# Stage boundary rework: head-stack prefetch spread over the last groups, and the completion waits for the xn and q/k parts stores carried into the attention stage

A Trainium2 kernel in raw Bass, reviewed for correctness before it was run.

## The reference

~~~python
import numpy as np
import jax
import jax.numpy as jnp
def _softmax(x, axis=-1):
    return jax.nn.softmax(x, axis=axis)
def _gelu(x):
    return jax.nn.gelu(x, approximate=True)
def _silu(x):
    return jax.nn.silu(x)
def _sigmoid(x):
    return jax.nn.sigmoid(x)
def _layernorm(x, axis=-1, eps=1e-05):
    m = jnp.mean(x, axis=axis, keepdims=True)
    v = jnp.var(x, axis=axis, keepdims=True)
    return (x - m) / jnp.sqrt(v + eps)
def _scatter_add(tgt, idx, src, axis=0):
    return tgt.at[idx].add(src)
def _segment_sum(src, seg, n):
    return jax.ops.segment_sum(src, seg, n)
kernel_name = 'mk_prb_d1_jaxref_r4_aa847f'
def setup_inputs(seed: int=0):
    np.random.seed(seed)
    _w = jnp.asarray
    def _L0_attn_setup():
        import jax, jax.numpy as jnp
        import numpy as np
        import math
        THETA = 500.0
        SCALE = 1.0
        NUM_HEADS = 16
        def apply_rope(t, theta=THETA, scale=SCALE):
            D = t.shape[-1]
            L = t.shape[-2]
            half = D // 2
            freqs = 1.0 / theta ** (jnp.arange(half, dtype=jnp.float32) / half)
            angles = scale * jnp.arange(L, dtype=jnp.float32)[:, None] * freqs[None, :]
            cos = jnp.cos(angles)
            sin = jnp.sin(angles)
            t1, t2 = (t[..., :half], t[..., half:])
            return jnp.concatenate([t1 * cos - t2 * sin, t1 * sin + t2 * cos], axis=-1)
        key = jax.random.key(seed)
        k1, k2, k3 = jax.random.split(key, 3)
        B, L, Dm = (2, 1024, 256)
        x = jax.random.normal(k1, (B, L, Dm), dtype=jnp.float32)
        w_qkv = jax.random.normal(k2, (Dm, 3 * Dm), dtype=jnp.float32) * (1.0 / math.sqrt(Dm))
        b_qkv = jnp.zeros((3 * Dm,), dtype=jnp.float32)
        w_out = jax.random.normal(k3, (Dm, Dm), dtype=jnp.float32) * (1.0 / math.sqrt(Dm))
        b_out = jnp.zeros((Dm,), dtype=jnp.float32)
        return {'x': x, 'w_qkv': w_qkv, 'b_qkv': b_qkv, 'w_out': w_out, 'b_out': b_out}
    _L0_attn_in = _L0_attn_setup()
    def _L0_ffn_setup():
        import jax, jax.numpy as jnp
        import numpy as np
        B, S, D, T = (4, 1024, 256, 8)
        key = jax.random.key(seed)
        k1, k2, k3, k4 = jax.random.split(key, 4)
        x = jax.random.normal(k1, (B, S, D), dtype=jnp.float32)
        tile_sigs = jax.random.normal(k2, (T, D), dtype=jnp.float32)
        bound = 1.0 / np.sqrt(D)
        W = jax.random.uniform(k3, (T, D, D), minval=-bound, maxval=bound, dtype=jnp.float32)
        b = jax.random.uniform(k4, (T, D), minval=-bound, maxval=bound, dtype=jnp.float32)
        return {'x': x, 'tile_sigs': tile_sigs, 'W': W, 'b': b}
    _L0_ffn_in = _L0_ffn_setup()
    _d = {'L0_attn_x': _L0_attn_in['x'], 'L0_attn_w_qkv': _L0_attn_in['w_qkv'], 'L0_attn_b_qkv': _L0_attn_in['b_qkv'], 'L0_attn_w_out': _L0_attn_in['w_out'], 'L0_attn_b_out': _L0_attn_in['b_out'], 'L0_ffn_tile_sigs': _L0_ffn_in['tile_sigs'], 'L0_ffn_W': _L0_ffn_in['W'], 'L0_ffn_b': _L0_ffn_in['b']}
    _x0 = _d['L0_attn_x']
    _d['L0_attn_x'] = jax.random.normal(jax.random.fold_in(jax.random.key(seed), 1), (2, 2048, 256), dtype=_x0.dtype)
    del _x0
    return _d
def reference(L0_attn_x, L0_attn_w_qkv, L0_attn_b_qkv, L0_attn_w_out, L0_attn_b_out, L0_ffn_tile_sigs, L0_ffn_W, L0_ffn_b):
    def _L0_attn_ref(x, w_qkv, b_qkv, w_out, b_out):
        import jax, jax.numpy as jnp
        import numpy as np
        import math
        THETA = 500.0
        SCALE = 1.0
        NUM_HEADS = 16
        def apply_rope(t, theta=THETA, scale=SCALE):
            D = t.shape[-1]
            L = t.shape[-2]
            half = D // 2
            freqs = 1.0 / theta ** (jnp.arange(half, dtype=jnp.float32) / half)
            angles = scale * jnp.arange(L, dtype=jnp.float32)[:, None] * freqs[None, :]
            cos = jnp.cos(angles)
            sin = jnp.sin(angles)
            t1, t2 = (t[..., :half], t[..., half:])
            return jnp.concatenate([t1 * cos - t2 * sin, t1 * sin + t2 * cos], axis=-1)
        B, L, Dm = x.shape
        H = NUM_HEADS
        Dh = Dm // H
        qkv = x @ w_qkv + b_qkv
        qkv = qkv.reshape(B, L, 3, H, Dh)
        qkv = jnp.swapaxes(qkv, 1, 3)
        q, k, v = (qkv[:, :, 0], qkv[:, :, 1], qkv[:, :, 2])
        q = apply_rope(q)
        k = apply_rope(k)
        scale = 1.0 / math.sqrt(Dh)
        w = jnp.einsum('bhqd,bhkd->bhqk', q, k * scale)
        w = jax.nn.softmax(w, axis=-1)
        o = jnp.einsum('bhqk,bhkd->bhqd', w, v)
        o = jnp.swapaxes(o, 1, 2).reshape(B, L, H * Dh)
        return o @ w_out + b_out
    def _L0_ffn_ref(x, tile_sigs, W, b):
        import jax, jax.numpy as jnp
        import numpy as np
        B, S, D, T = (4, 1024, 256, 8)
        scores = jnp.einsum('bsd,td->bst', x, jnp.sign(tile_sigs))
        idx = jnp.argmax(scores, axis=-1)
        all_out = jnp.einsum('bsd,tde->bste', x, W) + b[None, None]
        out = jnp.take_along_axis(all_out, idx[:, :, None, None], axis=2)
        return out[:, :, 0, :]
    x = L0_attn_x
    xn = _layernorm(x, axis=-1)
    x = x + _L0_attn_ref(xn, L0_attn_w_qkv, L0_attn_b_qkv, L0_attn_w_out, L0_attn_b_out) + _L0_ffn_ref(xn, L0_ffn_tile_sigs, L0_ffn_W, L0_ffn_b)
    return x
_drawn_inputs = setup_inputs
def setup_inputs(seed=0):
    import zlib
    import numpy as np
    out = dict(_drawn_inputs(seed))
    spreads = {'L0_attn_b_qkv': (0.0, 0.1), 'L0_attn_b_out': (0.0, 0.1)}
    factors = {}
    for name, (base, spread) in spreads.items():
        noise = np.random.default_rng([zlib.crc32(name.encode()), seed]).standard_normal(out[name].shape)
        drawn = base * np.exp(spread * noise) if base else spread * noise
        out[name] = jnp.asarray(drawn.astype(out[name].dtype))
    for name, factor in factors.items():
        out[name] = (out[name] * factor).astype(out[name].dtype)
    return out
~~~

## The kernel before

This version passed the check below.

Parts that the change does not touch are left out, as marked.

~~~python
from contextlib import ExitStack
import numpy as np
import concourse.bass as bass
from concourse import mybir
ALU = mybir.AluOpType
ACT = mybir.ActivationFunctionType
F32 = mybir.dt.float32
BF16 = mybir.dt.bfloat16
I32 = mybir.dt.int32
AX_X = mybir.AxisListType.X
P = 128
B, L, D = 2, 2048, 256
H = 16
DH = D // H
T = 8
THETA = 500.0
EPS = 1e-5
TOKENS = B * L
TILES = TOKENS // P
KD = D // P
GROUP = 512
GT = GROUP // P
GROUPS = L // GROUP
MB = 2 * KD
PARTS = 3
SLOTS = B * H
KT = L // P
QC = L // 512
HEAD_BUFS = 4
WIDE = 3
LEAD = 5
P_BUFS = 3
RS = 6 * DH
PAIRS = ((0, 0), (0, 1), (0, 2), (1, 0), (1, 1), (2, 0))
RA = RS + PARTS
LOG_P = P.bit_length() - 1
VW = 32
NT = TILES + T
FFN_TILES = (2, 2, 1, 1)
BODY_TILES = sum(FFN_TILES)
def build_tables():
    half = DH // 2
    freqs = (1.0 / np.float32(THETA) ** (np.arange(half, dtype=np.float32) / np.float32(half))).astype(np.float32)
    angles = np.arange(L, dtype=np.float32)[None, :] * freqs[:, None]
    cos, sin = np.cos(angles), np.sin(angles)
    heads = P // DH
    rope = np.stack([np.tile(np.concatenate([cos, cos]), (heads, 1)), np.tile(np.concatenate([-sin, sin]), (heads, 1))]).astype(np.float32)
    ident = np.eye(P, dtype=np.float32)
    swap = np.zeros((P, P), np.float32)
    for m in range(P):
        head, d = divmod(m, DH)
        swap[head * DH + (d + half) % DH, m] = 1.0
    pick = np.zeros((P, QC, DH + 1), np.float32)
    for c in range(QC):
        for d in range(DH + 1):
            pick[VW * c + d, c, d] = 1.0
    rank = np.arange(T, 0, -1, dtype=np.float32)[None, :]
    p = np.arange(P, dtype=np.float32)[:, None]
    before = (p < p.T).astype(np.float32)
    upto = np.tril(np.ones((T, T), np.float32)).reshape(1, -1).repeat(P, 0)
    tile_row = (P * np.arange(NT, dtype=np.float32))[None, :].repeat(P, 0)
    dispatch = np.concatenate([before, upto, tile_row, p], 1)
    token_id = (np.arange(P)[:, None] + P * np.arange(TILES)[None, :]).astype(np.int32)
    return rope, ident, swap, pick.reshape(P, -1), rank, dispatch, token_id
def routed_attention_kernel(nc, x, w_qkv, b_qkv, w_out, b_out, sigs_t, ffn_w, ffn_b,
                            bqk_cols, rope, ident, swap, pick, rank, dispatch, token_id, out):
    parts_dram = nc.dram_tensor("qk_parts", (PARTS, 2 * D, TOKENS), BF16, kind="Internal").ap()
    xn_dram = nc.dram_tensor("xn", (TOKENS, D), F32, kind="Internal").ap()
    id_dram = nc.dram_tensor("token_of_row", (NT * P, 1), I32, kind="Internal").ap()
    y_dram = nc.dram_tensor("ffn_sorted", (NT * P, D), F32, kind="Internal").ap()
    with ExitStack() as top:
        def keep(name, shape, dt=F32):
            return top.enter_context(nc.sbuf_tensor(name, shape, dt))
        v_sb = keep("v_sb", [P, TILES, D])
        q_st = [keep(f"q_st{i}", [P, L], BF16) for i in range(HEAD_BUFS)]
        k_st = [keep(f"k_st{i}", [P, L], BF16) for i in range(HEAD_BUFS)]
        stack_in = [top.enter_context(nc.semaphore(f"stack_in{i}")) for i in range(HEAD_BUFS)]
        onehot = keep("onehot", [P, TILES + 1, T], BF16)
        ident_sb = keep("ident_sb", [P, P])
        pick_sb = keep("pick_sb", [P, QC * (DH + 1)])
        wout_sb = keep("wout_sb", [P, KD, D])
        bout_row = keep("bout_row", [P, D])
        dispatch_sb = keep("dispatch_sb", [P, P + T * T + NT + 1])
        id_sb = keep("id_sb", [P, TILES], I32)
        ident_bf = keep("ident_bf", [P, P], BF16)
        stage_a(nc, x, w_qkv, b_qkv, w_out, b_out, sigs_t, bqk_cols, rope, ident, swap, pick, rank, dispatch, token_id,
                parts_dram, xn_dram, v_sb, onehot, ident_sb, ident_bf, pick_sb, wout_sb, bout_row, dispatch_sb, id_sb,
                q_st, k_st, stack_in)
        ffn_sb = keep("ffn_sb", [P, TILES, D])
        o_sb = keep("o_sb", [P, KT, SLOTS * DH])
        stage_b(nc, ffn_w, ffn_b, parts_dram, xn_dram, id_dram, y_dram, v_sb, ffn_sb, o_sb, onehot, ident_sb, ident_bf,
                pick_sb, dispatch_sb, id_sb, q_st, k_st, stack_in)
        stage_c(nc, x, out, o_sb, ffn_sb, ident_sb, wout_sb, bout_row)
def load_stacks(sp, parts_dram, q_st, k_st, signal, row, cols):
    for r, (qa, ka) in enumerate(PAIRS):
        sp.dma_start(q_st[r * DH:(r + 1) * DH, :], parts_dram[qa, bass.ds(row, DH), cols]).then_inc(signal, 16)
        sp.dma_start(k_st[r * DH:(r + 1) * DH, :], parts_dram[ka, bass.ds(row + D, DH), cols]).then_inc(signal, 16)
def stage_a(nc, x, w_qkv, b_qkv, w_out, b_out, sigs_t, bqk_cols, rope, ident, swap, pick, rank, dispatch, token_id,
            parts_dram, xn_dram, v_sb, onehot, ident_sb, ident_bf, pick_sb, wout_sb, bout_row, dispatch_sb, id_sb,
            q_st, k_st, stack_in):
    BODY = 2 * MB
    BODIES = B * GROUPS // 2
    LATE = 2 * (B - 1) + 5
    DRAIN = 4
    VN = D + T
    with ExitStack() as ctx:
        def sb(name, shape, dt=F32):
            return ctx.enter_context(nc.sbuf_tensor(name, shape, dt))
        def sem(name):
            return ctx.enter_context(nc.semaphore(name))
        wqk_sb = sb("wqk_sb", [P, KD, 2 * D])
        wvs_sb = sb("wvs_sb", [P, KD, VN])
        sig_sb = sb("sig_sb", [P, KD, T])
        sneg = sb("sneg", [P, KD, T])
        spos = sb("spos", [P, KD, T])
        swap_sb = sb("swap_sb", [P, P])
        cos_sb = sb("cos_sb", [P, TOKENS])
        sin_sb = sb("sin_sb", [P, TOKENS])
        bqk_raw = sb("bqk_raw", [P, MB])
        bqk = sb("bqk", [P, MB])
        bv_row = sb("bv_row", [P, D])
        rank_row = sb("rank_row", [P, T])
        eps_col = sb("eps_col", [P, 1])
        x_sb = [sb(f"x_sb{i}", [P, GT, D]) for i in range(2)]
# ... lines 125 to 136 left out
        qcos = [sb(f"qcos{i}", [P, GROUP]) for i in range(2)]
        qsin = [sb(f"qsin{i}", [P, GROUP]) for i in range(2)]
        roped = [sb(f"roped{i}", [P, GROUP]) for i in range(2)]
        rest = [sb(f"rest{i}", [P, GROUP]) for i in range(4)]
        parts = [sb(f"parts{i}", [P, PARTS, MB, GROUP], BF16) for i in range(2)]
        xt_ps = [ctx.enter_context(nc.psum_tensor(f"xt_ps{k}", [P, GROUP], F32)) for k in range(KD)]
        qk_ps = [ctx.enter_context(nc.psum_tensor(f"qk_ps{k}", [P, GROUP], F32)) for k in range(2)]
        sw_ps = [ctx.enter_context(nc.psum_tensor(f"sw_ps{k}", [P, GROUP], F32)) for k in range(2)]
        v_ps = [ctx.enter_context(nc.psum_tensor(f"v_ps{k}", [P, 512], F32)) for k in range(2)]
        norm_in = sem("norm_in")
        weights_in = sem("weights_in")
        small_in = sem("small_in")
        tables_in = sem("tables_in")
        late_in = sem("late_in")
        x_in = [sem(f"x_in{i}") for i in range(2)]
        consts_done = sem("consts_done")
        signs_done = sem("signs_done")
        stats_done = sem("stats_done")
        moments_done = sem("moments_done")
        std_done = sem("std_done")
        rstd_done = sem("rstd_done")
        xn_done = sem("xn_done")
        xt_mm = sem("xt_mm")
        xt_done = sem("xt_done")
        xn_out = [sem(f"xn_out{i}") for i in range(2)]
        qk_mm = sem("qk_mm")
        qk_done = sem("qk_done")
        v_mm = sem("v_mm")
        v_done = sem("v_done")
        gate_step = sem("gate_step")
        swap_mm = sem("swap_mm")
        qk_seen = sem("qk_seen")
        qcos_done = sem("qcos_done")
        qsin_done = sem("qsin_done")
        roped_done = sem("roped_done")
        hi_done = sem("hi_done")
        rest_done = sem("rest_done")
        mid_done = sem("mid_done")
        lo_done = sem("lo_done")
        parts_out = [sem(f"parts_out{i}") for i in range(2)]
        x_view = x.rearrange("b (g t p) d -> (b g) p t d", t=GT, p=P)
        xn_view = xn_dram.rearrange("(g t p) d -> g p t d", t=GT, p=P)
        block = ctx.enter_context(nc.Block())
        def exists(i, s):
            return not isinstance(i, int) or 0 <= i * BODY + s < BODIES * BODY
        def later(G, n):
            return not isinstance(G, int) or G >= n
        def group_exists(i, s):
            return exists(i, s // MB * MB)
        def group(i, s):
            return i * 2 + s // MB
        def bodies(engine, step):
            for s in range(BODY):
                step(0, s)
            with engine.Fori(1, BODIES - 1) as i:
                for s in range(BODY):
                    step(i, s)
            for s in range(BODY + DRAIN):
                step(BODIES - 1, s)
        def rows(view, G):
            return view[bass.ds(G, 1)].rearrange("a p t d -> (a p) t d")
        @block.sync
        def _(sp):
            def const(to, of, signal):
                sp.dma_start(to, of).then_inc(signal, 16)
            def load_x(i, s):
                G, g = group(i, s), s // MB % 2
                if later(G, 2):
                    sp.wait_ge(xn_done, G - 1)
                sp.dma_start(x_sb[g][:], rows(x_view, G)).then_inc(x_in[g], 16)
            def step(i, s):
                if s % MB or not exists(i, s):
                    return
                G, g = group(i, s), s // MB % 2
                if group_exists(i, s + 2 * MB):
                    load_x(i, s + 2 * MB)
                if isinstance(G, int) and G == B * GROUPS - 1:
                    for k in range(2):
                        sp.wait_ge(parts_out[k], 16 * PARTS * GROUPS // 2)
                    for h in range(HEAD_BUFS):
                        load_stacks(sp, parts_dram, q_st[h], k_st[h], stack_in[h], h * DH, slice(0, L))
                sp.wait_ge(xn_done, G + 1)
                sp.dma_start(rows(xn_view, G), xn_sb[g][:]).then_inc(xn_out[g], 16)
                sp.wait_ge(lo_done, (G + 1) * MB + 4)
                for a in range(PARTS):
                    sp.dma_start(parts_dram[a].rearrange("(m p) n -> p m n", p=P)[:, :, bass.ds(G * GROUP, GROUP)],
                                 parts[g][:, a]).then_inc(parts_out[g], 16)
            load_x(0, 0)
            const(ident_sb[:], ident, norm_in)
            const(wqk_sb[:], w_qkv[:, 0:2 * D].rearrange("(k p) n -> p k n", p=P), weights_in)
            load_x(0, MB)
            const(cos_sb[:, 0:L], rope[0], tables_in)
            bodies(sp, step)
            for g in range(2):
                sp.wait_ge(xn_out[g], 16 * BODIES)
                sp.wait_ge(parts_out[g], 16 * PARTS * BODIES)
        @block.scalar
        def _(act):
            act.dma_start(bqk_raw[:], bqk_cols).then_inc(small_in, 16)
            act.dma_start(sig_sb[:], sigs_t.rearrange("(k p) t -> p k t", p=P)).then_inc(small_in, 16)
            act.dma_start(wvs_sb[:, :, 0:D], w_qkv[:, 2 * D:3 * D].rearrange("(k p) n -> p k n", p=P)).then_inc(small_in, 16)
            act.dma_start(swap_sb[:], swap).then_inc(small_in, 16)
            act.dma_start(bv_row[:], b_qkv[2 * D:3 * D].partition_broadcast(P)).then_inc(small_in, 16)
            act.dma_start(rank_row[:], rank[0, :].partition_broadcast(P)).then_inc(small_in, 16)
            act.dma_start(sin_sb[:, 0:L], rope[1]).then_inc(tables_in, 16)
            act.wait_ge(consts_done, 1)
            def std_dev(i, s):
                act.wait_ge(moments_done, group(i, s) + 1)
                nc.scalar.activation(std[:], moments[:, :, 1], ACT.Sqrt, bias=eps_col[:]).then_inc(std_done, 1)
            def copy_xt(i, s):
                G, g = group(i, s), s // MB % 2
                act.wait_ge(xt_mm, G + 1)
                if later(G, 2):
                    act.wait_ge(v_mm, (G - 1) * GT)
                for k in range(KD):
                    last = nc.scalar.copy(xt_sb[g][:, k, :], xt_ps[k][:])
                last.then_inc(xt_done, 1)
            def add_bias(i, s):
                n, m = i * BODY + s, s % MB
                act.wait_ge(qk_mm, n + 1)
                act.wait_ge(swap_mm, n + 1)
                act.wait_ge(qcos_done, n + 1)
                nc.scalar.activation(qk_sb[s % 2][:], qk_ps[s % 2][:], ACT.Identity, bias=bqk[:, m:m + 1],
                                     scale=1.0 if m < KD else float(DH) ** -0.5).then_inc(qk_done, 1)
            def hi_part(i, s):
                G, g, m = group(i, s), s // MB % 2, s % MB
                act.wait_ge(roped_done, i * BODY + s + 3)
                if m == 0 and later(G, 2):
                    act.wait_ge(parts_out[g], (i + s // BODY) * 16 * PARTS)
                nc.scalar.copy(parts[g][:, 0, m, :], roped[s % 2][:]).then_inc(hi_done, 1)
            def mid_part(i, s):
# ... lines 268 to 270 left out
            def step(i, s):
# ... lines 272 to 275 left out
                if exists(i, s - 3):
                    mid_part(i, s - 3)
                if s % MB == 1 and group_exists(i, s + MB):
                    std_dev(i, s + MB)
                if s % MB == 3 and group_exists(i, s + MB):
                    copy_xt(i, s + MB)
            std_dev(0, 0)
# ... lines 283 to 286 left out
        def _(pool):
# ... lines 288 to 292 left out
            pool.dma_start(wout_sb[:], w_out.rearrange("(k p) n -> p k n", p=P)).then_inc(late_in, 16)
            pool.dma_start(pick_sb[:], pick).then_inc(late_in, 16)
            pool.dma_start(bout_row[:], b_out.partition_broadcast(P)).then_inc(late_in, 16)
            pool.dma_start(dispatch_sb[:], dispatch).then_inc(late_in, 16)
            pool.dma_start(id_sb[:], token_id).then_inc(late_in, 16)
            pool.wait_ge(tables_in, 32)
            def cos_product(i, s):
                n, G = i * BODY + s, group(i, s)
                if s == 0 and not isinstance(i, int):
                    pool.wait_ge(late_in, 16 * LATE)
                pool.wait_ge(qk_done, n + 1)
# ... lines 304 to 320 left out
        def _(dve):
# ... lines 322 to 338 left out
            def norm_rest(i, s):
# ... lines 340 to 343 left out
                if later(G, 2):
                    dve.wait_ge(xt_mm, G - 1)
                    dve.wait_ge(xn_out[g], (i + s // BODY) * 16)
                for t in range(GT):
                    last = nc.vector.tensor_scalar(xn_sb[g][:, t, :], x_sb[g][:, t, :], moments[:, t, 0:1],
# ... lines 349 to 356 left out
            def route(i, s):
                G = group(i, s)
# ... lines 359 to 372 left out
            def rope_sum(i, s):
                n, G = i * BODY + s, group(i, s)
                if s == 0 and not isinstance(i, int):
                    dve.wait_ge(late_in, 16 * LATE)
                dve.wait_ge(swap_mm, n + 3)
# ... lines 378 to 390 left out
            def step(i, s):
                if s % MB == 1 and exists(i, s - MB):
                    route(i, s - MB)
                if exists(i, s - 1):
                    take_v(i, s - 1)
                    rope_sum(i, s - 1)
                if s % MB == 2 and group_exists(i, s + MB) :
                    norm_rest(i, s + MB)
                if exists(i, s - 4):
                    lo_part(i, s - 4)
                if s % MB == 1 and group_exists(i, s + MB):
                    norm(i, s + MB)
            norm(0, 0)
# ... lines 404 to 407 left out
            nc.vector.tensor_copy(bqk[:, 0:KD], bqk_raw[:, 0:KD]).then_inc(consts_done, 1)
            nc.vector.tensor_scalar(bqk[:, KD:MB], bqk_raw[:, KD:MB], float(DH) ** -0.5, None, ALU.mult).then_inc(consts_done, 1)
            dve.wait_ge(signs_done, 2)
            nc.vector.tensor_tensor(wvs_sb[:, :, D:VN], spos[:], sneg[:], ALU.subtract).then_inc(signs_done, 1)
# ... lines 412 to 416 left out
        def _(pe):
# ... lines 418 to 440 left out
                pe.wait_ge(v_done, i * BODY + s + 1)
                for k in range(KD):
                    last = nc.tensor.matmul(v_ps[s % 2][:, 0:VN], xt_sb[g][:, k, t * P:(t + 1) * P], wvs_sb[:, k, :],
                                            start=(k == 0), stop=(k == KD - 1))
                last.then_inc(v_mm, 1)
            def swap_halves(i, s):
                pe.wait_ge(qk_done, i * BODY + s + 1)
                pe.wait_ge(qsin_done, i * BODY + s + 1)
                nc.tensor.matmul(sw_ps[s % 2][:], swap_sb[:], qk_sb[s % 2][:], start=True, stop=True).then_inc(swap_mm, 1)
            def step(i, s):
                if exists(i, s):
                    project(i, s)
                if s % MB == MB - 1 and group_exists(i, s + MB):
                    transposes(i, s + MB)
                if exists(i, s - 1):
                    project_v(i, s - 1)
                    swap_halves(i, s - 1)
            pe.wait_ge(norm_in, 16)
            transposes(0, 0)
            pe.wait_ge(weights_in, 16)
            pe.wait_ge(small_in, 16 * 6)
            pe.wait_ge(signs_done, 3)
            bodies(pe, step)
def stage_b(nc, ffn_w, ffn_b, parts_dram, xn_dram, id_dram, y_dram, v_sb, ffn_sb, o_sb, onehot, ident_sb, ident_bf,
            pick_sb, dispatch_sb, id_sb, q_st, k_st, stack_in):
    PICK = DH + 1
    SHIFT = PARTS * KT
    LOADS = 2 * len(PAIRS)
    FETCHES = 3
    FFN_TURN_AT = (3, 7)
    FFN_AT = (5, 9)
    O_AT = 2
    TURN_AT = KT - LEAD + 1
    FIRST_USES = (KT + LEAD) * QC + 1
    BODIES = SLOTS // HEAD_BUFS
    PLACE_STEPS = 18
    with ExitStack() as ctx:
        def sb(name, shape, dt=F32):
            return ctx.enter_context(nc.sbuf_tensor(name, shape, dt))
        def psum(name, shape):
            return ctx.enter_context(nc.psum_tensor(name, shape, F32))
        def sem(name):
            return ctx.enter_context(nc.semaphore(name))
        vh = [sb(f"vh{i}", [P, KT, VW]) for i in range(HEAD_BUFS)]
        xs = [sb(f"xs{i}", [P, D]) for i in range(BODY_TILES)]
        w_tile = [sb(f"w_tile{i}", [P, KD * D]) for i in range(BODY_TILES)]
        b_tile = [sb(f"b_tile{i}", [P, D]) for i in range(BODY_TILES)]
        idx = [sb(f"idx{i}", [P, FETCHES], I32) for i in range(BODY_TILES)]
        xs_t = [sb(f"xs_t{i}", [P, D]) for i in range(2)]
# ... lines 490 to 550 left out
        back_in = sem("back_in")
        block = ctx.enter_context(nc.Block())
        def target(kt):
            return 1 + (kt + LEAD) // KT, (kt + LEAD) % KT
        def bodies(engine, slot_work):
            for u in range(HEAD_BUFS):
                slot_work(u, 0, u)
            with engine.Fori(1, BODIES - 1) as i:
                for u in range(HEAD_BUFS):
                    slot_work(i * HEAD_BUFS + u, i, u)
            for u in range(HEAD_BUFS):
                slot_work(SLOTS - HEAD_BUFS + u, BODIES - 1, u)
        def known(slot, n):
            return isinstance(slot, int) and slot == n
        def searched(slot, kt):
            return not (isinstance(slot, int) and slot + target(kt)[0] >= SLOTS)
        def ffn_tiles(slot, i, u):
            if known(i, 0):
                return []
            tiles = [sum(FFN_TILES[:u]) + n for n in range(FFN_TILES[u])]
            return [c for c in tiles if not isinstance(i, int) or (i - 1) * BODY_TILES + c < NT]
        def uses_in(slot):
            i, u = divmod(slot, HEAD_BUFS)
            return (KT * QC + 2 + 2 * len(ffn_tiles(slot, i, u)) - (slot == 0) - (slot == SLOTS - 1)
                    - QC * sum(not searched(slot, kt) for kt in range(KT)))
        def base(slot, i, u):
            if isinstance(slot, int):
                return FIRST_USES + sum(uses_in(n) for n in range(slot))
            body_uses = sum(uses_in(HEAD_BUFS + n) for n in range(HEAD_BUFS))
            return i * body_uses + (base(HEAD_BUFS + u, 1, u) - body_uses)
        def free_at(slot, i, u, k):
# ... lines 582 to 585 left out
            else:
                n = slot - 1 if isinstance(slot, int) else HEAD_BUFS + u - 1
                uses = uses_in(n)
                if not isinstance(slot, int) and u == 0 or isinstance(slot, int) and slot == HEAD_BUFS:
                    return base(slot, i, u)
            return base(slot, i, u) + max(m for m in range(uses) if m % WIDE == k) - uses + 1
        @block.sync
        def _(sp):
            def load_slot(b, h, slot, u):
                sp.wait_ge(o_read, slot - HEAD_BUFS + 1)
                row, cols = h * DH, slice(b * L, (b + 1) * L)
                load_stacks(sp, parts_dram, q_st[u], k_st[u], stack_in[u], row, cols)
            def store_ffn(m, c):
                t = m * BODY_TILES + c
                sp.wait_ge(ffn_done, t + 1 + BODY_TILES)
                rows = y_dram[t * P:(t + 1) * P, :] if isinstance(m, int) else y_view[bass.ds(t, 1)].rearrange("n p d -> (n p) d")
                sp.dma_start(rows, y_tile[c % 2][:]).then_inc(y_stored[c % 2], 16)
            def load_body(b, j, stores):
                for u in range(HEAD_BUFS):
                    load_slot(b, j * HEAD_BUFS + u, j * HEAD_BUFS + (b * H + u), u)
                    if stores is not None:
                        for c in range(sum(FFN_TILES[:u]), sum(FFN_TILES[:u + 1])):
                            store_ffn(stores, c)
            y_view = y_dram.rearrange("(n p) d -> n p d", p=P)
            for c in range(2):
                sp.sem_inc(y_stored[c], 16)
            sp.wait_ge(ids_zero, 1)
            sp.dma_start(id_dram.rearrange("(p n) a -> p (n a)", p=P), no_ids[:]).then_inc(ids_zero_out, 16)
            sp.wait_ge(ids_out, 16 * TILES)
            sp.dma_start(token_of[:], id_dram.rearrange("(p n) a -> p (n a)", p=P)).then_inc(ids_in, 16)
            load_body(0, 1, None)
            with sp.Fori(2, H // HEAD_BUFS) as j:
                load_body(0, j, j - 2)
            with sp.Fori(0, H // HEAD_BUFS) as j:
                load_body(1, j, j + (H // HEAD_BUFS - 2))
            m = NT // BODY_TILES
            for c in range(NT % BODY_TILES):
                store_ffn(m, c)
            for c in range(2):
                sp.wait_ge(y_stored[c], 16 * (1 + NT // 2))
        @block.gpsimd
        def _(pool):
            for i in range(HEAD_BUFS):
                pool.memset(vh[i][:], 0.0).then_inc(ones_done, 1)
            pool.wait_ge(ones_done, HEAD_BUFS)
            for i in range(HEAD_BUFS):
                pool.memset(vh[i][:, :, DH:DH + 1], 1.0).then_inc(ones_done, 1)
            pool.memset(no_ids[:], 0).then_inc(ids_zero, 1)
            pool.wait_ge(ones_done, 2 * HEAD_BUFS)
            def take_v(b, h, slot, u):
                if not known(slot, u):
                    pool.wait_ge(o_read, slot - HEAD_BUFS + 1)
                nc.gpsimd.tensor_copy(vh[u][:, :, 0:DH], v_sb[:, b * KT:(b + 1) * KT, bass.ds(h * DH, DH)]).then_inc(vh_done, 1)
            def fetch(m, c):
                t = m * BODY_TILES + c
# ... lines 641 to 647 left out
            def take_body(b, j, m):
                for u in range(HEAD_BUFS):
                    take_v(b, j * HEAD_BUFS + u, j * HEAD_BUFS + (b * H + u), u)
                    for c in range(sum(FFN_TILES[:u]), sum(FFN_TILES[:u + 1])):
                        if not isinstance(m, int) or m * BODY_TILES + c < NT:
                            fetch(m, c)
            w_rows = ffn_w.rearrange("t (p k) n -> (t p) (k n)", k=KD)
# ... lines 655 to 658 left out
            for n in range(TILES):
                nc.gpsimd.indirect_dma_start(id_dram, bass.IndirectOffsetOnAxis(id_place[:, n:n + 1], 0), id_sb[:, n:n + 1], None).then_inc(ids_out, 16)
            pool.wait_ge(ids_in, 16)
            with pool.Fori(1, H // HEAD_BUFS) as j:
                take_body(0, j, j - 1)
            with pool.Fori(0, H // HEAD_BUFS - 1) as j:
                take_body(1, j, j + (H // HEAD_BUFS - 1))
            take_body(1, H // HEAD_BUFS - 1, BODIES - 2)
            for c in range(2):
                pool.wait_ge(y_stored[c], 16 * (1 + NT // 2))
# ... lines 669 to 672 left out
        def _(act):
            def load_shift(slot, u):
                act.wait_ge(shift_read, slot + 1)
                for a in range(PARTS):
                    act.dma_start(q_st[u][RS + a:RS + a + 1, :].rearrange("a (t q) -> a t q", q=P),
                                  shift_rows[a * KT:(a + 1) * KT, :]).then_inc(shift_in, 16)
            def slot_work(slot, i, u):
                for kt in range(KT):
                    if kt >= P_BUFS:
                        act.wait_ge(pv_mm, slot * KT + kt - P_BUFS + 1)
                    for half in range(2):
                        act.wait_ge(st_mm, slot * 2 * KT + 2 * kt + half + 1)
                        nc.scalar.activation(probs[kt % P_BUFS][:, half * (L // 2):(half + 1) * (L // 2)], st_ps[half][:],
                                             ACT.Exp).then_inc(exp_done, 1)
                    if kt == TURN_AT + 1 and not known(slot, SLOTS - 1):
                        load_shift(slot + 1, (u + 1) % HEAD_BUFS)
                act.wait_ge(pv_mm, slot * KT + KT)
# ... lines 690 to 693 left out
        def _(dve):
            dve.memset(shift[:], 0.0).then_inc(rows_set, 1)
            for i in range(HEAD_BUFS):
                dve.memset(k_st[i][RS:RA, :], 1.0).then_inc(rows_set, 1)
            dve.wait_ge(rows_set, 1 + HEAD_BUFS)
            nc.vector.tensor_copy(before[:], dispatch_sb[:, 0:P]).then_inc(before_set, 1)
            dve.memset(ones[:], 1.0).then_inc(before_set, 1)
            dve.sem_inc(ffn_done, BODY_TILES)
# ... lines 702 to 704 left out
            def shift_chain(step, slot, maxima, last_read):
                part = [shift[:, a * KT:(a + 1) * KT] for a in range(PARTS)]
                if step == 0:
                    dve.wait_ge(wide_read, last_read)
# ... lines 709 to 722 left out
            def take_shift(slot, use, k):
                if not known(slot, 0):
                    dve.wait_ge(shift_in, slot * 16 * PARTS)
                dve.wait_ge(wide_mm, use)
                nc.vector.tensor_copy(shift_rows[:], wide_ps[k % WIDE][:].bitcast(BF16)[0:SHIFT, 0:P]).then_inc(shift_read, 1)
                dve.wait_ge(shift_read, slot + 1)
                dve.sem_inc(wide_read, 1)
            def take_o(slot, use, k):
                turned = wide_ps[k % WIDE][:, 0:KT * PICK].rearrange("p (t d) -> p t d", d=PICK)
                dve.wait_ge(wide_mm, use)
                nc.vector.reciprocal(rden[:], turned[:, :, DH]).then_inc(rden_done, 1)
                dve.wait_ge(rden_done, slot + 1)
                nc.vector.tensor_tensor(o_sb[:].rearrange("p (q c) n -> p c q n", c=KT // QC)[:, :, :, bass.ds(slot * DH, DH)],
                                        turned[:, :, 0:DH].rearrange("p (c q) d -> p c q d", q=QC),
                                        rden[:].rearrange("p (c q) -> p c q", q=QC).unsqueeze(3).broadcast_to([P, KT // QC, QC, DH]),
                                        ALU.mult).then_inc(wide_read, 1)
            def take_turned(use, k, c):
# ... lines 740 to 747 left out
            def dispatch_tokens():
                count = place_ps[:, TILES * T:(TILES + 1) * T]
                upto = dispatch_sb[:, P:P + T * T].rearrange("p (e f) -> p e f", f=T)
                tile_row = dispatch_sb[:, P + T * T:P + T * T + NT]
                own_row = dispatch_sb[:, P + T * T + NT:P + T * T + NT + 1]
                dve.wait_ge(place_mm, 1)
                step = 0
# ... lines 755 to 780 left out
            def slot_work(slot, i, u):
# ... lines 782 to 784 left out
                for kt in range(KT):
                    ahead, qt = target(kt)
                    for j in range(QC):
# ... lines 788 to 790 left out
                        step = (kt - (KT - LEAD)) * QC + j
                        if 0 <= step < 6 and not known(slot, SLOTS - 1):
                            shift_chain(step, slot + 1, maxima, last_read)
                    if kt == KT - LEAD - 1:
                        last_read = first + k
                    if kt == O_AT and not known(slot, 0):
                        take_o(slot - 1, first + k + 1, k)
                        k += 1
                    for n, c in enumerate(ffn):
# ... lines 800 to 802 left out
                        if kt == FFN_AT[n]:
                            take_ffn((i - 1) * BODY_TILES + c, i - 1, first + k + 1, k, c)
                            k += 1
                    if kt == TURN_AT and not known(slot, SLOTS - 1):
                        take_shift(slot + 1, first + k + 1, k)
                        k += 1
# ... lines 809 to 820 left out
            bodies(dve, slot_work)
            take_o(SLOTS - 1, base(SLOTS, BODIES, 0) + 1, 0)
        @block.tensor
        def _(pe):
            pe.wait_ge(ones_done, 2 * HEAD_BUFS)
            pe.wait_ge(rows_set, 1 + HEAD_BUFS)
            def search(k, n, qt, j):
                nc.tensor.matmul(wide_ps[k % WIDE][:], q_st[n][0:RS, qt * P:(qt + 1) * P], k_st[n][0:RS, j * 512:(j + 1) * 512],
                                 start=True, stop=True).then_inc(wide_mm, 1)
            def scores(slot, u, kt, half):
                if not (known(slot, 0) and kt == 0):
                    pe.wait_ge(exp_done, slot * 2 * KT + 2 * kt + half - 1)
                for c in range(2):
                    q0 = half * (L // 2) + c * 512
                    last = nc.tensor.matmul(st_ps[half][:, c * 512:(c + 1) * 512], k_st[u][0:RA, kt * P:(kt + 1) * P],
                                            q_st[u][0:RA, q0:q0 + 512], start=True, stop=True)
                last.then_inc(st_mm, 1)
            def values(slot, u, kt):
# ... lines 839 to 850 left out
            def turn_o(slot, k):
                pe.wait_ge(o_read, slot + 1)
                for c in range(QC):
                    mm = nc.tensor.matmul(wide_ps[k % WIDE][:, c * QC * PICK:(c + 1) * QC * PICK], o_acc[:, c * P:(c + 1) * P],
                                          pick_sb[:], start=True, stop=True)
                mm.then_inc(wide_mm, 1)
            def turn_tokens(m, k, c):
# ... lines 858 to 867 left out
            def slot_work(slot, i, u):
                k = 0
                ffn = ffn_tiles(slot, i, u)
                turned = None
                pe.wait_ge(shift_in, (slot + 1) * 16 * PARTS)
                for kt in range(KT):
                    ahead, qt = target(kt)
                    n = (u + ahead) % HEAD_BUFS
                    if qt == 0 and searched(slot, kt):
                        pe.wait_ge(stack_in[n], (i + (u + ahead) // HEAD_BUFS + 1) * 16 * LOADS)
                    for j in range(QC):
                        if searched(slot, kt):
# ... lines 880 to 882 left out
                        if j < 2:
                            scores(slot, u, kt, j)
                        if j == 2 and kt:
                            values(slot, u, kt - 1)
                    if kt == O_AT and not known(slot, 0):
                        pe.wait_ge(wide_read, free_at(slot, i, u, k))
                        turn_o(slot - 1, k)
# ... lines 890 to 906 left out
            COLS = (TILES + 1) * T
# ... lines 908 to 913 left out
            for qt in range(KT + LEAD):
                if qt % KT == 0:
                    pe.wait_ge(stack_in[qt // KT], 16 * LOADS)
                for j in range(QC):
                    if k >= WIDE:
# ... lines 919 to 925 left out
            bodies(pe, slot_work)
            pe.wait_ge(wide_read, base(SLOTS, BODIES, 0))
            turn_o(SLOTS - 1, 0)
def stage_c(nc, x, out, o_sb, ffn_sb, ident_sb, wout_sb, bout_row):
    BUFS = 4
    AHEAD = 2
    LAG = 1
    with ExitStack() as ctx:
        def sb(name, shape, dt=F32):
            return ctx.enter_context(nc.sbuf_tensor(name, shape, dt))
        def sem(name):
            return ctx.enter_context(nc.semaphore(name))
# ... lines 938 to 942 left out
        ot_ps = [ctx.enter_context(nc.psum_tensor(f"ot_ps{i}", [P, 512], F32)) for i in range(BUFS)]
        y_ps = [ctx.enter_context(nc.psum_tensor(f"y_ps{i}", [P, 512], F32)) for i in range(BUFS)]
# ... lines 945 to 955 left out
        HALF = 2 * BUFS
# ... lines 957 to 1053 left out
_INS = ["L0_attn_x", "L0_attn_w_qkv", "L0_attn_b_qkv", "L0_attn_w_out", "L0_attn_b_out", "L0_ffn_tile_sigs", "L0_ffn_W",
        "L0_ffn_b"]
def kernel(**inputs):
# ... lines 1057 to 1062 left out
    def give(name, a):
        a = _np.ascontiguousarray(a)
        arrays[name] = a
        args.append(nc.dram_tensor(name, a.shape, _mybir.dt.from_np(a.dtype), kind="ExternalInput").ap())
# ... lines 1067 to 1071 left out
    out = nc.dram_tensor("out_dram", (B, L, D), _mybir.dt.float32, kind="ExternalOutput").ap()
# ... lines 1073 to 1076 left out
~~~

## The change

The change shortens the seam between the projection stage and the attention stage. The stacks for heads 0 and 1 are now loaded one per group during the last body of stage A, and heads 2 and 3 are loaded by the sync engine as stage B opens. The semaphores `xn_out` and `parts_out` move to the outer scope. Stage A can then end without waiting for its last DRAM stores, and stage B waits for them just before the first work that depends on the stored data.

~~~diff
--- before.py
+++ after.py
@@ -74,8 +74,10 @@
         v_sb = keep("v_sb", [P, TILES, D])
         q_st = [keep(f"q_st{i}", [P, L], BF16) for i in range(HEAD_BUFS)]
         k_st = [keep(f"k_st{i}", [P, L], BF16) for i in range(HEAD_BUFS)]
         stack_in = [top.enter_context(nc.semaphore(f"stack_in{i}")) for i in range(HEAD_BUFS)]
+        xn_out = [top.enter_context(nc.semaphore(f"xn_out{i}")) for i in range(2)]
+        parts_out = [top.enter_context(nc.semaphore(f"parts_out{i}")) for i in range(2)]
         onehot = keep("onehot", [P, TILES + 1, T], BF16)
         ident_sb = keep("ident_sb", [P, P])
         pick_sb = keep("pick_sb", [P, QC * (DH + 1)])
         wout_sb = keep("wout_sb", [P, KD, D])
@@ -84,21 +86,21 @@
         id_sb = keep("id_sb", [P, TILES], I32)
         ident_bf = keep("ident_bf", [P, P], BF16)
         stage_a(nc, x, w_qkv, b_qkv, w_out, b_out, sigs_t, bqk_cols, rope, ident, swap, pick, rank, dispatch, token_id,
                 parts_dram, xn_dram, v_sb, onehot, ident_sb, ident_bf, pick_sb, wout_sb, bout_row, dispatch_sb, id_sb,
-                q_st, k_st, stack_in)
+                q_st, k_st, stack_in, xn_out, parts_out)
         ffn_sb = keep("ffn_sb", [P, TILES, D])
         o_sb = keep("o_sb", [P, KT, SLOTS * DH])
         stage_b(nc, ffn_w, ffn_b, parts_dram, xn_dram, id_dram, y_dram, v_sb, ffn_sb, o_sb, onehot, ident_sb, ident_bf,
-                pick_sb, dispatch_sb, id_sb, q_st, k_st, stack_in)
+                pick_sb, dispatch_sb, id_sb, q_st, k_st, stack_in, xn_out, parts_out)
         stage_c(nc, x, out, o_sb, ffn_sb, ident_sb, wout_sb, bout_row)
 def load_stacks(sp, parts_dram, q_st, k_st, signal, row, cols):
     for r, (qa, ka) in enumerate(PAIRS):
         sp.dma_start(q_st[r * DH:(r + 1) * DH, :], parts_dram[qa, bass.ds(row, DH), cols]).then_inc(signal, 16)
         sp.dma_start(k_st[r * DH:(r + 1) * DH, :], parts_dram[ka, bass.ds(row + D, DH), cols]).then_inc(signal, 16)
 def stage_a(nc, x, w_qkv, b_qkv, w_out, b_out, sigs_t, bqk_cols, rope, ident, swap, pick, rank, dispatch, token_id,
             parts_dram, xn_dram, v_sb, onehot, ident_sb, ident_bf, pick_sb, wout_sb, bout_row, dispatch_sb, id_sb,
-            q_st, k_st, stack_in):
+            q_st, k_st, stack_in, xn_out, parts_out):
     BODY = 2 * MB
     BODIES = B * GROUPS // 2
     LATE = 2 * (B - 1) + 5
     DRAIN = 4
@@ -157,9 +159,8 @@
         rstd_done = sem("rstd_done")
         xn_done = sem("xn_done")
         xt_mm = sem("xt_mm")
         xt_done = sem("xt_done")
-        xn_out = [sem(f"xn_out{i}") for i in range(2)]
         qk_mm = sem("qk_mm")
         qk_done = sem("qk_done")
         v_mm = sem("v_mm")
         v_done = sem("v_done")
@@ -172,9 +173,8 @@
         hi_done = sem("hi_done")
         rest_done = sem("rest_done")
         mid_done = sem("mid_done")
         lo_done = sem("lo_done")
-        parts_out = [sem(f"parts_out{i}") for i in range(2)]
         x_view = x.rearrange("b (g t p) d -> (b g) p t d", t=GT, p=P)
         xn_view = xn_dram.rearrange("(g t p) d -> g p t d", t=GT, p=P)
         block = ctx.enter_context(nc.Block())
         def exists(i, s):
@@ -209,13 +209,13 @@
                     return
                 G, g = group(i, s), s // MB % 2
                 if group_exists(i, s + 2 * MB):
                     load_x(i, s + 2 * MB)
-                if isinstance(G, int) and G == B * GROUPS - 1:
+                if isinstance(i, int) and i == BODIES - 1:
+                    h = G - 2 * i
                     for k in range(2):
                         sp.wait_ge(parts_out[k], 16 * PARTS * GROUPS // 2)
-                    for h in range(HEAD_BUFS):
-                        load_stacks(sp, parts_dram, q_st[h], k_st[h], stack_in[h], h * DH, slice(0, L))
+                    load_stacks(sp, parts_dram, q_st[h], k_st[h], stack_in[h], h * DH, slice(0, L))
                 sp.wait_ge(xn_done, G + 1)
                 sp.dma_start(rows(xn_view, G), xn_sb[g][:]).then_inc(xn_out[g], 16)
                 sp.wait_ge(lo_done, (G + 1) * MB + 4)
                 for a in range(PARTS):
@@ -226,11 +226,8 @@
             const(wqk_sb[:], w_qkv[:, 0:2 * D].rearrange("(k p) n -> p k n", p=P), weights_in)
             load_x(0, MB)
             const(cos_sb[:, 0:L], rope[0], tables_in)
             bodies(sp, step)
-            for g in range(2):
-                sp.wait_ge(xn_out[g], 16 * BODIES)
-                sp.wait_ge(parts_out[g], 16 * PARTS * BODIES)
         @block.scalar
         def _(act):
             act.dma_start(bqk_raw[:], bqk_cols).then_inc(small_in, 16)
             act.dma_start(sig_sb[:], sigs_t.rearrange("(k p) t -> p k t", p=P)).then_inc(small_in, 16)
@@ -461,9 +458,9 @@
             pe.wait_ge(small_in, 16 * 6)
             pe.wait_ge(signs_done, 3)
             bodies(pe, step)
 def stage_b(nc, ffn_w, ffn_b, parts_dram, xn_dram, id_dram, y_dram, v_sb, ffn_sb, o_sb, onehot, ident_sb, ident_bf,
-            pick_sb, dispatch_sb, id_sb, q_st, k_st, stack_in):
+            pick_sb, dispatch_sb, id_sb, q_st, k_st, stack_in, xn_out, parts_out):
     PICK = DH + 1
     SHIFT = PARTS * KT
     LOADS = 2 * len(PAIRS)
     FETCHES = 3
@@ -608,8 +605,13 @@
                             store_ffn(stores, c)
             y_view = y_dram.rearrange("(n p) d -> n p d", p=P)
             for c in range(2):
                 sp.sem_inc(y_stored[c], 16)
+            for u in range(2, HEAD_BUFS):
+                load_stacks(sp, parts_dram, q_st[u], k_st[u], stack_in[u], u * DH, slice(0, L))
+            for g in range(2):
+                sp.wait_ge(xn_out[g], 16 * (B * GROUPS // 2))
+                sp.wait_ge(parts_out[g], 16 * PARTS * (B * GROUPS // 2))
             sp.wait_ge(ids_zero, 1)
             sp.dma_start(id_dram.rearrange("(p n) a -> p (n a)", p=P), no_ids[:]).then_inc(ids_zero_out, 16)
             sp.wait_ge(ids_out, 16 * TILES)
             sp.dma_start(token_of[:], id_dram.rearrange("(p n) a -> p (n a)", p=P)).then_inc(ids_in, 16)
~~~

## The check

The check is the build for the chip, then a run in the instruction-level simulator with its race detector on. The run must end, and the outputs must be finite and agree with the reference within bounds. The ways it can end:

A. it passes
B. a data race: two accesses to the same memory (SBUF, PSUM or DRAM) that nothing orders, a PSUM bank conflict among them
C. a semaphore race: a wait that different increments can meet, or an increment or clear that is not ordered with a wait and can change what the wait sees
D. deadlock or hang: instructions wait on each other for ever, whether the build finds the cycle, the simulator stops, or the run times out
E. NaN or inf turns up in an output or on the way
F. wrong values: finite, but they differ from the reference by more than the check allows
G. a read of memory that was never written or still holds another tile's data, or an access out of bounds
H. the build refuses the kernel: no space, an operand or instruction that the hardware rules do not allow, or a check of the builder such as low-precision accumulation
I. the chip stops the program with an error

## The review, before the run

**Prefetch indices.** `BODIES` is 4 and `BODY` is 8. The last pass runs s = 0..11, and s = 8 fails `exists` (24 + 8 = 32). So `h = G - 2 * i` is 0 at G = 6 and 1 at G = 7. Stage B loads u = 2 and 3. Each `stack_in` receives 12 × 16 once, which matches `16 * LOADS`. Safe.

**DRAM order for batch 0.** The stacks read tokens 0..2047, which are groups 0 to 3. `sp.wait_ge(parts_out[k], 16 * PARTS * GROUPS // 2)` is 96, or two groups of 48 per parity. Stores of groups 4 and 5 cannot supply those counts early. `hi_part` for those groups waits for 96 first, and the stores wait on `lo_done`. Safe at G = 6 as it was at G = 7.

**DRAM order for batch 1 and xn.** In stage B the sync engine waits for `xn_out` ≥ 64 and `parts_out` ≥ 192, the full totals. The id store, `ids_in`, and `load_body` all follow. Pool gathers xn only after `pool.wait_ge(ids_in, 16)`. Safe.

**Semaphore life and deadlock.** Both pairs now live in `top`, so late increments cannot land in a reused semaphore. The new waits depend only on DMAs already issued. The reload of `q_st[2]` waits for `o_read` ≥ 3. The `k_st` memset touches rows 96..98, while the loads touch rows 0..95. Safe.

**SBUF reuse: the least trusted place.** `xn_sb` and `parts` are still local to stage A's `ExitStack`. The deleted closing waits were the only ones covering the last stores that read them. In-loop waits cover group G-2 only: `hi_part` waits on `parts_out[g]`, and `norm_rest` waits on `xn_out[g]`. Groups 6 and 7 can therefore still be reading both buffers of each pair when the block closes. An engine barrier does not show that a DMA issued by the sync engine has finished; the Trainium skill's DMA page gives only the full completion count as proof.

The freed space must be reused. Long-lived tensors take about 71 KB per partition. Stage A's locals take about 115 KB, of which `parts` is 2 × 12,288 bytes at the top. `ffn_sb` and `o_sb` add 32 KB each, and stage B adds its own buffers. All of these side by side would exceed the roughly 208 KB usable.

Taking stack allocation and estimating the omitted lines, offsets from the end of the long-lived tensors are:
- `xn_sb` is near 49–57 KB, inside `o_sb` (32.8–65.5 KB).
- `parts[0]` is near 90.6–102.9 KB and `parts[1]` near 102.9–115.2 KB.
- Stage B's `vh`, `xs`, `w_tile`, `b_tile`, `idx` and `xs_t` end near 100.4 KB. The omitted declarations follow, including `probs`, `shift`, `no_ids`, `before` and `ones`. Some of them must lie over `parts[1]`.

Only the sync engine performs the moved waits. DVE opens with `dve.memset(shift[:], 0.0)`, and Pool opens with memsets including `no_ids`. ACT writes `probs` once PE has scores, and PE needs only `stack_in[0]` and `stack_in[1]` for that. Those loads were issued before group 7's parts stores. `take_o(0)` writes `o_sb` at slot 1. PE first depends on a post-wait sync DMA at slot 2, kt = 11, through `stack_in[0]` at its second count.

Even if queue order counted, `stack_in[2]` is not awaited until slot 0, kt = 11, after the first `probs` writes. So a stage B write can meet a stage A DMA read with nothing ordering the two.

**Remaining checks.** Shapes, dtypes, PSUM banks and arithmetic do not change. Wrong values would need the overwrite to win in time, and the race detector should report the pair first. A pass would need the detector to treat the block boundary as ordering DMAs, or every overlapping buffer to be written only after the sync wait.

A 0.19, B 0.72, C 0.03, D 0.01, E 0.01, F 0.02, G 0.01, H 0.01, I 0.00

Forecast: B

## The result

The version read memory that it had not written, or went out of bounds.

~~~text
RuntimeError: Attempt to read data for sbuf tensor parts1 (id: 64) accessed memory that's potentially conflicting with
  - no_ids (line 476, 
~~~

## The repair

A later version passed the same check. Against the failing version:

~~~diff
--- before.py
+++ after.py
@@ -69,43 +69,41 @@
     id_dram = nc.dram_tensor("token_of_row", (NT * P, 1), I32, kind="Internal").ap()
     y_dram = nc.dram_tensor("ffn_sorted", (NT * P, D), F32, kind="Internal").ap()
     with ExitStack() as top:
         def keep(name, shape, dt=F32):
             return top.enter_context(nc.sbuf_tensor(name, shape, dt))
         v_sb = keep("v_sb", [P, TILES, D])
         q_st = [keep(f"q_st{i}", [P, L], BF16) for i in range(HEAD_BUFS)]
         k_st = [keep(f"k_st{i}", [P, L], BF16) for i in range(HEAD_BUFS)]
         stack_in = [top.enter_context(nc.semaphore(f"stack_in{i}")) for i in range(HEAD_BUFS)]
-        xn_out = [top.enter_context(nc.semaphore(f"xn_out{i}")) for i in range(2)]
-        parts_out = [top.enter_context(nc.semaphore(f"parts_out{i}")) for i in range(2)]
         onehot = keep("onehot", [P, TILES + 1, T], BF16)
         ident_sb = keep("ident_sb", [P, P])
         pick_sb = keep("pick_sb", [P, QC * (DH + 1)])
         wout_sb = keep("wout_sb", [P, KD, D])
         bout_row = keep("bout_row", [P, D])
         dispatch_sb = keep("dispatch_sb", [P, P + T * T + NT + 1])
         id_sb = keep("id_sb", [P, TILES], I32)
         ident_bf = keep("ident_bf", [P, P], BF16)
         stage_a(nc, x, w_qkv, b_qkv, w_out, b_out, sigs_t, bqk_cols, rope, ident, swap, pick, rank, dispatch, token_id,
                 parts_dram, xn_dram, v_sb, onehot, ident_sb, ident_bf, pick_sb, wout_sb, bout_row, dispatch_sb, id_sb,
-                q_st, k_st, stack_in, xn_out, parts_out)
+                q_st, k_st, stack_in)
         ffn_sb = keep("ffn_sb", [P, TILES, D])
         o_sb = keep("o_sb", [P, KT, SLOTS * DH])
         stage_b(nc, ffn_w, ffn_b, parts_dram, xn_dram, id_dram, y_dram, v_sb, ffn_sb, o_sb, onehot, ident_sb, ident_bf,
-                pick_sb, dispatch_sb, id_sb, q_st, k_st, stack_in, xn_out, parts_out)
+                pick_sb, dispatch_sb, id_sb, q_st, k_st, stack_in)
         stage_c(nc, x, out, o_sb, ffn_sb, ident_sb, wout_sb, bout_row)
 def load_stacks(sp, parts_dram, q_st, k_st, signal, row, cols):
     for r, (qa, ka) in enumerate(PAIRS):
         sp.dma_start(q_st[r * DH:(r + 1) * DH, :], parts_dram[qa, bass.ds(row, DH), cols]).then_inc(signal, 16)
         sp.dma_start(k_st[r * DH:(r + 1) * DH, :], parts_dram[ka, bass.ds(row + D, DH), cols]).then_inc(signal, 16)
 def stage_a(nc, x, w_qkv, b_qkv, w_out, b_out, sigs_t, bqk_cols, rope, ident, swap, pick, rank, dispatch, token_id,
             parts_dram, xn_dram, v_sb, onehot, ident_sb, ident_bf, pick_sb, wout_sb, bout_row, dispatch_sb, id_sb,
-            q_st, k_st, stack_in, xn_out, parts_out):
+            q_st, k_st, stack_in):
     BODY = 2 * MB
     BODIES = B * GROUPS // 2
     LATE = 2 * (B - 1) + 5
     DRAIN = 4
     VN = D + T
     with ExitStack() as ctx:
         def sb(name, shape, dt=F32):
             return ctx.enter_context(nc.sbuf_tensor(name, shape, dt))
         def sem(name):
@@ -167,18 +165,20 @@
         gate_step = sem("gate_step")
         swap_mm = sem("swap_mm")
         qk_seen = sem("qk_seen")
         qcos_done = sem("qcos_done")
         qsin_done = sem("qsin_done")
         roped_done = sem("roped_done")
         hi_done = sem("hi_done")
         rest_done = sem("rest_done")
         mid_done = sem("mid_done")
+        xn_out = [sem(f"xn_out{i}") for i in range(2)]
+        parts_out = [sem(f"parts_out{i}") for i in range(2)]
         lo_done = sem("lo_done")
         x_view = x.rearrange("b (g t p) d -> (b g) p t d", t=GT, p=P)
         xn_view = xn_dram.rearrange("(g t p) d -> g p t d", t=GT, p=P)
         block = ctx.enter_context(nc.Block())
         def exists(i, s):
             return not isinstance(i, int) or 0 <= i * BODY + s < BODIES * BODY
         def later(G, n):
             return not isinstance(G, int) or G >= n
         def group_exists(i, s):
@@ -221,18 +221,21 @@
                 for a in range(PARTS):
                     sp.dma_start(parts_dram[a].rearrange("(m p) n -> p m n", p=P)[:, :, bass.ds(G * GROUP, GROUP)],
                                  parts[g][:, a]).then_inc(parts_out[g], 16)
             load_x(0, 0)
             const(ident_sb[:], ident, norm_in)
             const(wqk_sb[:], w_qkv[:, 0:2 * D].rearrange("(k p) n -> p k n", p=P), weights_in)
             load_x(0, MB)
             const(cos_sb[:, 0:L], rope[0], tables_in)
             bodies(sp, step)
+            for g in range(2):
+                sp.wait_ge(xn_out[g], 16 * BODIES)
+                sp.wait_ge(parts_out[g], 16 * PARTS * BODIES)
         @block.scalar
         def _(act):
             act.dma_start(bqk_raw[:], bqk_cols).then_inc(small_in, 16)
             act.dma_start(sig_sb[:], sigs_t.rearrange("(k p) t -> p k t", p=P)).then_inc(small_in, 16)
             act.dma_start(wvs_sb[:, :, 0:D], w_qkv[:, 2 * D:3 * D].rearrange("(k p) n -> p k n", p=P)).then_inc(small_in, 16)
             act.dma_start(swap_sb[:], swap).then_inc(small_in, 16)
             act.dma_start(bv_row[:], b_qkv[2 * D:3 * D].partition_broadcast(P)).then_inc(small_in, 16)
             act.dma_start(rank_row[:], rank[0, :].partition_broadcast(P)).then_inc(small_in, 16)
             act.dma_start(sin_sb[:, 0:L], rope[1]).then_inc(tables_in, 16)
@@ -453,19 +456,19 @@
                     project_v(i, s - 1)
                     swap_halves(i, s - 1)
             pe.wait_ge(norm_in, 16)
             transposes(0, 0)
             pe.wait_ge(weights_in, 16)
             pe.wait_ge(small_in, 16 * 6)
             pe.wait_ge(signs_done, 3)
             bodies(pe, step)
 def stage_b(nc, ffn_w, ffn_b, parts_dram, xn_dram, id_dram, y_dram, v_sb, ffn_sb, o_sb, onehot, ident_sb, ident_bf,
-            pick_sb, dispatch_sb, id_sb, q_st, k_st, stack_in, xn_out, parts_out):
+            pick_sb, dispatch_sb, id_sb, q_st, k_st, stack_in):
     PICK = DH + 1
     SHIFT = PARTS * KT
     LOADS = 2 * len(PAIRS)
     FETCHES = 3
     FFN_TURN_AT = (3, 7)
     FFN_AT = (5, 9)
     O_AT = 2
     TURN_AT = KT - LEAD + 1
     FIRST_USES = (KT + LEAD) * QC + 1
@@ -602,21 +605,18 @@
                     load_slot(b, j * HEAD_BUFS + u, j * HEAD_BUFS + (b * H + u), u)
                     if stores is not None:
                         for c in range(sum(FFN_TILES[:u]), sum(FFN_TILES[:u + 1])):
                             store_ffn(stores, c)
             y_view = y_dram.rearrange("(n p) d -> n p d", p=P)
             for c in range(2):
                 sp.sem_inc(y_stored[c], 16)
             for u in range(2, HEAD_BUFS):
                 load_stacks(sp, parts_dram, q_st[u], k_st[u], stack_in[u], u * DH, slice(0, L))
-            for g in range(2):
-                sp.wait_ge(xn_out[g], 16 * (B * GROUPS // 2))
-                sp.wait_ge(parts_out[g], 16 * PARTS * (B * GROUPS // 2))
             sp.wait_ge(ids_zero, 1)
             sp.dma_start(id_dram.rearrange("(p n) a -> p (n a)", p=P), no_ids[:]).then_inc(ids_zero_out, 16)
             sp.wait_ge(ids_out, 16 * TILES)
             sp.dma_start(token_of[:], id_dram.rearrange("(p n) a -> p (n a)", p=P)).then_inc(ids_in, 16)
             load_body(0, 1, None)
             with sp.Fori(2, H // HEAD_BUFS) as j:
                 load_body(0, j, j - 2)
             with sp.Fori(0, H // HEAD_BUFS) as j:
                 load_body(1, j, j + (H // HEAD_BUFS - 2))
~~~

## Which parts matter

Each of these was run through the same check:

- only the part of the repair at lines 176 to 176 (from `lo_done = sem("lo_done")`) of the failing version: was refused by the build ("AssertionError: semaphore name "xn_out0" already allocated /   line 1077, in kernel: routed_attention_kernel(nc, *args, out) /   line 88, in routed_attention_kernel: stage_a(nc, x, w_qkv, b_qkv, w_out, b_out, sigs_t, bqk_cols, rope, ident, swap, pick, rank, dispatch, token_id,")
- only the part of the repair at lines 230 to 230 (from `@block.scalar`) of the failing version: passed the check

## Why

The fault is the deletion of the closing waits at the end of stage A's sync stream: `sp.wait_ge(xn_out[g], 16 * BODIES)` and `sp.wait_ge(parts_out[g], 16 * PARTS * BODIES)`. The change moved both semaphores to the outer scope and put waits with the same totals into stage B's sync stream. The buffers those stores read, `parts` and `xn_sb`, stayed local to stage A.

For `parts1` the unguarded reader can be counted out. The in-loop wait in `hi_part` for G = 7 (i = 3, s = 4, g = 1) asks `parts_out[1]` for 3 × 48 = 144, which covers groups 1, 3 and 5. Only group 7's three stores from `parts[1]` are left without a wait inside stage A.

The order of events is this:
1. The sync engine issues group 7's three stores from `parts[1]`. Its remaining steps return at once, and its stream in stage A ends.
2. Stage A's `ExitStack` gave its SBUF back when the kernel was built, and stage B's tensors were allocated over it. Line 476 of the failing version is the `nc.sbuf_tensor` line in stage B's `sb` helper. So `no_ids` is a stage B tensor, and the message sets it against `parts1`.
3. Pool reaches `pool.memset(no_ids[:], 0).then_inc(ids_zero, 1)` after waiting only for its own `ones_done`. No Pool wait before it in stage B depends on `parts_out`.
4. The moved waits stand on the sync engine, after the loads for heads 2 and 3 and before `sp.wait_ge(ids_zero, 1)`. They hold back the sync engine's later DMAs, such as the one that reads `no_ids`. They do not hold back Pool's write to it.

A store's read of `parts1` then meets memory that `no_ids` has taken, and the simulator refuses the read.

The run of parts decides what cures it. Putting back the closing waits at line 230 alone passed. They hold the sync stream of stage A until `xn_out` reaches 64 and `parts_out` reaches 192 per buffer. These are the full counts of all four stores or groups per parity, so the stores' reads of `xn_sb` and `parts` are finished before stage A's sync stream ends. That Pool begins stage B after that end rests on the block boundary, whose code is not printed, and on the passing run. This restores the missing order; it does not merely quiet the checker.

The other parts of the repair are tidying. Moving the semaphores back into stage A and dropping the parameters is not needed. Removing stage B's waits is not needed either: in the passing run of line 230 alone they were still there, already satisfied. The piece at line 176 alone was refused because `xn_out0` was still allocated in the outer scope, which says nothing about the fault.

The prefetch part is not at fault. Loading heads 0 and 1 during the last body, and heads 2 and 3 as stage B opens, stays in the repaired version, which passed.

Some things are not settled. The message is cut off after the first conflicting tensor, so others may have followed. No run restores the `parts_out` waits without the `xn_out` waits, so whether the latter are needed for the check was not run. By the code, the last `xn_sb` stores lose their only completion wait in stage A as well.

## On a chip

It could do harm on a chip, depending on timing, though it was not run there: Pool's memset could put zeros into bytes of `parts1` that a store has yet to read, and wrong q/k parts of group 7 (the last 512 tokens of batch 1) would reach DRAM with no error. This rests on the code, which orders nothing between the two, and on the Trainium skill's page "DMA: Bandwidth & Descriptors", by which only the full completion count shows that a DMA's data has landed.

## The review in hindsight

The review named the cause and the place. It wrote that "The deleted closing waits were the only ones covering the last stores that read them", listed `no_ids` among the stage B tensors of which some must lie over `parts[1]`, and noted that only the sync engine performs the moved waits. The message names one such pair.

It chose another letter. The step was "the race detector should report the pair first", which set the race against wrong values alone; whether the race detector or a refused read comes first is not settled by the code. The access at risk is a DMA still reading under the name of `parts1`, a tensor whose scope has closed and whose bytes a later tensor has taken. That also fits G's wording about memory holding another tile's data, yet G was given 0.01. With the cause this certain, the two letters deserved to share the weight.

Its clearing of the prefetch indices and the `stack_in` counts is borne out by the repaired version, which keeps the prefetch and passed.

## What to carry to other kernels

When a completion wait is moved past the end of a scope, list both sides of the DMA it covered: readers of the destination, and every later owner of the source buffer. Widening the semaphore's life does not widen the buffer's life. A wait on one engine does not by itself hold back another engine that writes the reused memory, so check, for every engine and DMA that writes the reused bytes, what orders its first write after the full count.
